# A change to a kernel

A Trainium2 kernel in raw Bass. Each change is traced through the code before it is run; then its result is given, and at the end why.

## The inputs

From the reference program:

~~~python
kernel_name = 'mk_prb_d2_jaxref_r8_19a2d9'
~~~

The reference program's inputs, by name, type and shape:

~~~text
L0_attn_x: float32 [8, 512, 128]
L0_attn_w_in: float32 [384, 128]
L0_attn_b_in: float32 [384]
L0_attn_w_out: float32 [128, 128]
L0_attn_b_out: float32 [128]
L0_ffn_weight_q: int8 [128, 128]
L0_ffn_weight_scale: float32 [128]
L0_ffn_bias: float32 [128]
L1_attn_Wk: float32 [128, 128]
L1_attn_bk: float32 [128]
L1_attn_Wq: float32 [128, 128]
L1_attn_bq: float32 [128]
L1_attn_Wv: float32 [128, 128]
L1_attn_bv: float32 [128]
L1_ffn_norm_scale: float32 [128]
L1_ffn_w_router: float32 [8, 128]
L1_ffn_w_up: float32 [8, 512, 128]
L1_ffn_w_down: float32 [8, 128, 256]
~~~

## The kernel

This version passes the check below. Parts that the changes do not touch are left out, as marked.

~~~python
from contextlib import ExitStack
import concourse.bass as bass
from concourse import mybir
F32 = mybir.dt.float32
BF16 = mybir.dt.bfloat16
I32 = mybir.dt.int32
U32 = mybir.dt.uint32
ALU = mybir.AluOpType
ACT = mybir.ActivationFunctionType
AX = mybir.AxisListType
P = 128
NB = 8
T = 512
NT = T // P
H = 16
HD = P // H
HG = 4
STEPS = H // HG
UNITS = 2 * NT
SLOTS = STEPS * UNITS
MAGIC = 12582912.0
NEG = -1e30
ONE_PAIR = 1.0 + 16256 / 2 ** 23
QTERMS = (0, 0, 0, 1, 1, 2)
KTERMS = (0, 1, 2, 0, 1, 0)
NTERM = len(QTERMS)
# ... lines 27 to 47 stand in the diff
    def sb(name, shape, dt=F32):
        return ctx.enter_context(nc.sbuf_tensor(name, shape, dt))
    def sem(name):
        return ctx.enter_context(nc.semaphore(name))
    w_in = sb("w_in", [P, 3 * P])
    w_out = sb("w_out", [P, P])
    wq8 = sb("wq8", [P, P // 4], mybir.dt.int32)
    wq = sb("wq", [P, P], BF16)
    b_col = sb("b_col", [P, 2])
    bq_col = sb("bq_col", [P, 1])
    bv_row = sb("bv_row", [P, P])
    ws_row = sb("ws_row", [P, P])
    bo_row = sb("bo_row", [P, P])
    fb_row = sb("fb_row", [P, P])
# ... lines 62 to 68 stand in the diff
    stats = sb("stats", [P, NT, 6])
    mv = sb("mv", [P, NT, 2])
    veps = sb("veps", [P, NT])
    rstd = sb("rstd", [P, NT])
    xn = sb("xn", [P, NT, P])
    amax = sb("amax", [P, NT])
    xscale = sb("xscale", [P, NT])
    xrec = sb("xrec", [P, NT])
    t1 = sb("t1", [P, NT, P])
    t2 = sb("t2", [P, NT, P])
    xq = sb("xq", [P, NT, P], BF16)
    xqT = sb("xqT", [P, T], BF16)
    base0 = sb("base0", [P, NT, P])
    base1 = sb("base1", [P, NT, P])
    ffn = sb("ffn", [P, NT, P])
    base2 = sb("base2", [P, NT, P])
    base_r = sb("base_r", [P, NT, P])
    xnT = [sb(f"xnT{i}", [P, T]) for i in range(2)]
    qf, kf, rq, rk = (sb(n, [P, T]) for n in ("qf", "kf", "rq", "rk"))
# ... lines 88 to 98 stand in the diff
    ctxn = sb("ctxn", [P, NT, P])
    ctxT = sb("ctxT", [P, T])
    x1s, dma_x1 = buf["x1s"], buf["x1_stored"]
    A = [ctx.enter_context(nc.psum_tensor(f"A{i}", [P, 512], F32)) for i in range(2)]
    SB = [ctx.enter_context(nc.psum_tensor(f"SB{i}", [P, 2, 512], F32)) for i in range(2)]
    PV = ctx.enter_context(nc.psum_tensor("PV", [P, 512], F32))
    misc = ctx.enter_context(nc.psum_tensor("misc", [P, 512], F32))
    early = [A[0], A[1]] + [SB[i][:, j, :] for i in range(2) for j in range(2)]
# ... lines 107 to 119 stand in the diff
     act_bq, act_xnT, act_xqT, act_qf, act_q1, act_q2, act_kf, act_k1, act_k2, act_exp, act_pv, act_mT, act_ctxT,
     pe_xnT, pe_q, pe_k, pe_xqT, pe_ffn, pe_v, pe_A, pe_B, pe_PV, pe_mT, pe_ctx, pe_ctxT, pe_out) = (
        s[n] for n in names)
    NCONST = 8
    MASKS = (1, 3, 5, 6)
    NMASK = MASKS[-1]
    def batches(eng, body):
        body(0, 0, True, False)
        with eng.Fori(0, (NB - 2) // 2) as i:
            body(2 * i + 1, 1, False, False)
# ... lines 130 to 133 left out
    def _(sp):
        def wait(sem, value):
            sp.wait_ge(sem, value)
            if not isinstance(value, int):
                sp.sem_inc(sp_passed)
# ... lines 139 to 141 left out
            sp.dma_start(xb[:], xv[g]).then_inc(dma_x, 16)
        def store_parts(g, which):
            tile, done, ready = ((qp, dma_pq, pool_q3), (kp, dma_pk, pool_k3))[which]
            wait(ready, g + 1)
            sp.dma_start(parts_dram[g, which].rearrange("s e t -> e s t"), tile[:]).then_inc(done, 16)
        def load_q(g, pg):
            wait(dma_pq, 16 * (g + 1))
            for par in range(2):
                for n, count, part in QRUNS:
                    r0 = 64 * par + HD * n
# ... lines 152 to 166 stand in the diff
            if not (isinstance(step, int) and step == 0):
# ... lines 168 to 175 stand in the diff
        sp.dma_start(wq8[:], wqT).then_inc(dma_w, 16)
        sp.dma_start(b_col[:], b_in[0:2 * P].rearrange("(c p) -> p c", p=P),
                     allow_slow_non_contiguous=True).then_inc(dma_w, 16)
        for row, src in ((bv_row, b_in[2 * P:3 * P]), (ws_row, wscale), (bo_row, b_out), (fb_row, fbias)):
            sp.dma_start(row[:], src.partition_broadcast(P)).then_inc(dma_w, 16)
        wait(pool_b0, 1)
        wait(dve_xn, NT)
# ... lines 183 to 191 stand in the diff
        store_parts(1, 0)
        store_parts(1, 1)
# ... lines 194 to 201 stand in the diff
                wait(pool_b0, b + 2)
                wait(dve_xn, NT * (b + 2))
                load_x((b + 2) % NB)
                if not first:
                    wait(pe_B, SLOTS * b)
                load_q(b + 1, o)
            place_max(STEPS * b + 1, 1, p)
            if not last:
                load_k(b + 1, o)
            if not first:
# ... lines 212 to 218 left out
            if not last:
# ... lines 220 to 222 left out
                wait(pool_b2, b + 3)
# ... lines 224 to 228 left out
        for dst, src in later:
            sp.dma_start(dst[:], src).then_inc(dma_later, 16)
# ... lines 231 to 235 left out
        wait(dma_stack, 16 * NLOAD * NB)
        wait(dma_later, 16 * (2 + len(later)))
    @block.gpsimd
    def _(pool):
        def wait(sem, value):
            pool.wait_ge(sem, value)
            if not isinstance(value, int):
                pool.sem_inc(pool_passed)
        pool.memset(ident[:], 0.0).then_inc(pool_const, 1)
        pool.memset(ident16[:], 0.0).then_inc(pool_const, 1)
        pool.memset(mask_lo, 0.0).then_inc(pool_const, 1)
        pool.memset(mask_hi, 0.0).then_inc(pool_const, 1)
        pool.memset(mhalf[:], -0.5).then_inc(pool_const, 1)
        wait(pool_const, 5)
# ... lines 250 to 264 stand in the diff
            wait(pool_ve, g + 1)
            pool.tensor_tensor(rstd[:], veps[:], mhalf[:], ALU.pow).then_inc(pool_rs, 1)
        def base_x(g):
            wait(dve_xn, NT * (g + 1))
            if not (isinstance(g, int) and g == 0):
                wait(pool_b1, g)
            pool.tensor_tensor(base0[:], xb[:], xn[:], ALU.add).then_inc(pool_b0, 1)
        def quant_scale(g):
            wait(dve_xr, g + 1)
            for i in range(NT):
                pool.tensor_scalar(t1[:, i, :], xn[:, i, :], xrec[:, i:i + 1], MAGIC, ALU.mult, ALU.add)\
                    .then_inc(pool_t1, 1)
        def quant_clip(g):
            wait(pool_t1, NT * (g + 1))
            pool.tensor_scalar(t2[:], t1[:], MAGIC - 128, MAGIC + 127, ALU.max, ALU.min).then_inc(pool_t2, 1)
        def quant_int(g):
            wait(pool_t2, g + 1)
            if not (isinstance(g, int) and g == 0):
                wait(pe_xqT, g)
            pool.tensor_scalar(xq[:], t2[:], MAGIC, None, ALU.subtract).then_inc(pool_xq, 1)
        def base_bias(g):
            wait(pool_b0, g + 1)
            pool.tensor_tensor(base1[:], base0[:], bsum_row[:].unsqueeze(1).to_broadcast([P, NT, P]), ALU.add)\
                .then_inc(pool_b1, 1)
        def base_ffn(g):
            wait(pool_b1, g + 1)
# ... lines 291 to 293 left out
            pool.tensor_tensor(base2[:], base1[:], ffn[:], ALU.add).then_inc(pool_b2, 1)
        def rest(g, which):
            full, tile, out, done, first_part, last_part, n = (
                (qf, qp, rq, pool_rq, act_q1, pool_q3, act_qf), (kf, kp, rk, pool_rk, act_k1, pool_k3, act_kf))[which]
            wait(n, g + 1)
            wait(first_part, g + 1)
            pool.tensor_tensor(out[:], full[:], tile[:, 0, :], ALU.subtract).then_inc(done, 1)
        def third(g, which):
            tile, r, done, second, last = ((qp, rq, pool_q3, act_q2, dma_pq), (kp, rk, pool_k3, act_k2, dma_pk))[which]
            wait(second, g + 1)
            if not (isinstance(g, int) and g == 0):
                wait(last, 16 * g)
            pool.tensor_tensor(tile[:, 2, :], r[:], tile[:, 1, :], ALU.subtract).then_inc(done, 1)
        def masks(b, hg, kt):
            wait(act_exp, SLOTS * b + UNITS * hg + 2 * kt + 2)
            if kt > 0:
                blk = Pb[:, kt, :, 0:P]
                pool.affine_select(out=blk, in_=blk, compare_op=ALU.is_ge, fill=0.0, base=0,
                                   pattern=[[0, HG], [1, P]], channel_multiplier=-1).then_inc(pool_mask, 1)
            if kt < NT - 1:
                w = window(kt)[1]
                blk = Pb[:, kt, :, w - P:w]
                pool.affine_select(out=blk, in_=blk, compare_op=ALU.is_ge, fill=0.0, base=0,
# ... lines 317 to 330 stand in the diff
        rest(1, 1)
        third(1, 0)
        third(1, 1)
        wait(dve_const, 2)
        base_bias(0)
        base_x(1)
        base_ffn(0)
# ... lines 338 to 344 stand in the diff
            g = b + 2
            for u in range(SLOTS):
                if not last:
                    if u == 8:
                        rstd_of(g)
                    if u == 14:
                        base_x(g)
                    if u == 16:
                        quant_scale(g)
                    if u == 18:
# ... lines 355 to 368 left out
                if u % 2 == 1:
                    masks(b, u // UNITS, (u % UNITS) // 2)
        batches(pool, body)
        for dst, value in ((buf["tri"], 1.0), (buf["ones"], 1.0), (buf["mhalf"], -0.5)):
            pool.memset(dst[:], value).then_inc(pool_later, 1)
        wait(pool_later, 3)
        pool.affine_select(out=buf["tri"][:], in_=buf["tri"][:], compare_op=ALU.is_gt, fill=0.0, base=0,
                           pattern=[[1, P]], channel_multiplier=-1).then_inc(pool_later, 1)
    @block.scalar
    def _(act):
        act.wait_ge(dma_w, 16 * NCONST)
        SC = float(HD) ** -0.5
        act.activation(bq_col[:], b_col[:, 0:1], ACT.Copy, scale=SC).then_inc(act_bq, 1)
        def evac_xnT(g, pg):
            act.wait_ge(pe_xnT, g + 1)
            act.activation(xnT[pg][:], misc[:], ACT.Copy).then_inc(act_xnT, 1)
        def evac_q(g):
# ... lines 386 to 388 left out
            else:
                act.wait_ge(pool_rq, g)
# ... lines 391 to 393 left out
        def evac_k(g):
            act.wait_ge(pe_k, g + 1)
            if not (isinstance(g, int) and g == 0):
                act.wait_ge(pool_rk, g)
                act.wait_ge(dma_pk, 16 * g)
            act.activation(kf[:], misc[:], ACT.Identity, bias=b_col[:, 1:2]).then_inc(act_kf, 1)
            act.activation(kp[:, 0, :], misc[:], ACT.Identity, bias=b_col[:, 1:2]).then_inc(act_k1, 1)
        def second(g, which):
            tile, r, need, done = ((qp, rq, pool_rq, act_q2), (kp, rk, pool_rk, act_k2))[which]
            act.wait_ge(need, g + 1)
            act.activation(tile[:, 1, :], r[:], ACT.Copy).then_inc(done, 1)
        def evac_xqT(g):
            act.wait_ge(pe_xqT, g + 1)
            act.activation(xqT[:], misc16, ACT.Copy).then_inc(act_xqT, 1)
        def evac_mT(step, hg):
# ... lines 409 to 415 stand in the diff
            act.wait_ge(pe_B, SLOTS * b + u + 1)
            if not (isinstance(b, int) and b == 0 and hg == 0) and half == 0:
                act.wait_ge(pe_PV, NT * (STEPS * b + hg - 1) + kt + 1)
            act.activation(Pb[:, kt, 2 * half:2 * half + 2, 0:w], SB[u % 2][:, :, 0:w], ACT.Exp).then_inc(act_exp, 1)
        def evac_pv(step, hg):
            act.wait_ge(pe_PV, NT * (step + 1))
            if hg == 0 and not (isinstance(step, int) and step == 0):
                act.wait_ge(pe_ctx, step)
            act.activation(cs[:, hg, :], PV[:], ACT.Copy).then_inc(act_pv, 1)
        def evac_ctxT(g):
            act.wait_ge(pe_ctxT, g + 1)
            act.activation(ctxT[:], misc[:], ACT.Copy).then_inc(act_ctxT, 1)
        evac_xnT(0, 0)
        evac_q(0)
        second(0, 0)
        evac_k(0)
        second(0, 1)
# ... lines 433 to 436 left out
        second(1, 0)
        second(1, 1)
        evac_mT(0, 0)
        evac_xqT(1)
        def body(b, p, first, last):
            for u in range(SLOTS):
# ... lines 443 to 449 left out
                if not last:
# ... lines 451 to 456 left out
                    if u == 23:
                        second(b + 2, 0)
                    if u == 24:
                        evac_xqT(b + 2)
                    if u == 25:
                        second(b + 2, 1)
# ... lines 463 to 466 left out
    def _(dve):
# ... lines 468 to 477 left out
        def norm(g, tiles):
            if 0 in tiles:
                dve.wait_ge(pool_rs, g + 1)
                if not (isinstance(g, int) and g == 0):
                    dve.wait_ge(pe_xnT, g)
                    dve.wait_ge(pool_t1, NT * g)
            for i in tiles:
                nc.vector.tensor_scalar(xn[:, i, :], xb[:, i, :], mv[:, i, 0:1], rstd[:, i:i + 1],
                                        ALU.subtract, ALU.mult).then_inc(dve_xn, 1)
        def absmax(g):
            dve.wait_ge(dve_xn, NT * (g + 1))
            nc.vector.tensor_reduce(amax[:], xn[:], AX.X, ALU.max, apply_absolute_value=True).then_inc(dve_amax, 1)
# ... lines 490 to 496 left out
        def ffn_out(g, tiles):
            if 0 in tiles:
                dve.wait_ge(pe_ffn, g + 1)
                if not (isinstance(g, int) and g == 0):
                    dve.wait_ge(pool_b2, g)
            for i in tiles:
                nc.vector.scalar_tensor_tensor(ffn[:, i, :], misc[:, i * P:(i + 1) * P], xscale[:, i:i + 1],
                                               ws_row[:], ALU.mult, ALU.mult).then_inc(dve_ffn, 1)
        def evac_v(g, pg):
            dve.wait_ge(pe_v, g + 1)
            if isinstance(g, int) and g == 0:
                dve.wait_ge(dve_const, 6)
            elif not (isinstance(g, int) and g == 1):
                dve.wait_ge(pe_PV, STEPS * NT * (g - 1))
            nc.vector.tensor_tensor(Va[pg][:, :, :, 0:HD], misc[:].rearrange("p (i h d) -> p i h d", i=NT, d=HD),
                                    bv_row[:].rearrange("p (h d) -> p h d", d=HD).unsqueeze(1)
# ... lines 513 to 532 stand in the diff
            nc.vector.reciprocal(rec[:, qb, :], v[:, :, HD:HD + 1].rearrange("p h w -> p (h w)")).then_inc(dve_rec, 1)
            dve.wait_ge(dve_rec, NT * g + qb + 1)
            nc.vector.tensor_tensor(ctxn[:, qb, :].rearrange("p (h d) -> p h d", d=HD), v[:, :, 0:HD],
                                    rec[:, qb, :].unsqueeze(2).to_broadcast([P, H, HD]), ALU.mult).then_inc(dve_ctx, 1)
        def out_x1(g):
            dve.wait_ge(pe_out, g + 1)
# ... lines 539 to 548 stand in the diff
        absmax(0)
        scales(0)
# ... lines 551 to 558 stand in the diff
        for va in Va:
            nc.vector.memset(va[:], 0.0).then_inc(dve_const, 1)
# ... lines 561 to 568 stand in the diff
        scales(1)
        for u in range(UNITS):
            maxima(0, u, 0, early)
        max_parts(0, 0)
        for u in range(UNITS // 2):
            maxima(1, u, 1, early)
        ffn_out(1, range(NT))
        def body(b, p, first, last):
            for u in range(SLOTS):
                hg = u // UNITS
                step = STEPS * b + hg
                if u == 2 and first:
                    max_parts(1, 1)
                for n, v in ahead(u, first):
                    if not (last and hg + n >= STEPS):
                        maxima(step + n, v, (hg + n) % 2)
                if u % UNITS == 1 and not (first and hg == 0) and not (last and hg == STEPS - 1):
                    max_parts(step + 1, (hg + 1) % 2)
# ... lines 587 to 608 left out
        for qb in range(NT):
            context(NB - 1, qb, (misc, A[0], A[1], PV)[qb])
        out_x1(NB - 1)
    @block.tensor
    def _(pe):
        def turn_xn(g, before):
            pe.wait_ge(dve_xn, NT * (g + 1))
            pe.wait_ge(*before)
            for i in range(NT):
                mm = nc.tensor.transpose(misc[:, i * P:(i + 1) * P], xn[:, i, :], ident[:])
            mm.then_inc(pe_xnT, 1)
# ... lines 620 to 624 left out
        def values(g, pg, before):
            pe.wait_ge(act_xnT, g + 1)
            pe.wait_ge(*before)
            for i in range(NT):
                mm = nc.tensor.matmul(misc[:, i * P:(i + 1) * P], xnT[pg][:, i * P:(i + 1) * P],
                                      w_in[:, 2 * P:3 * P], start=True, stop=True)
            mm.then_inc(pe_v, 1)
        def turn_xq(g, before):
            pe.wait_ge(pool_xq, g + 1)
            pe.wait_ge(*before)
            for i in range(NT):
                mm = nc.tensor.transpose(misc16[:, i * P:(i + 1) * P], xq[:, i, :], ident16[:])
            mm.then_inc(pe_xqT, 1)
        def ffn_mm(g, before):
            pe.wait_ge(act_xqT, g + 1)
            pe.wait_ge(*before)
            for i in range(NT):
                mm = nc.tensor.matmul(misc[:, i * P:(i + 1) * P], xqT[:, i * P:(i + 1) * P], wq[:],
# ... lines 643 to 669 stand in the diff
            if u % UNITS == 0:
                pe.wait_ge(dma_m, 32 * (STEPS * b + hg + 1))
            if not (isinstance(b, int) and b == 0 and u < 2):
                pe.wait_ge(act_exp, SLOTS * b + u - 1)
# ... lines 674 to 682 stand in the diff
            if kt == 0 and not (isinstance(step, int) and step == 0):
                pe.wait_ge(act_pv, step)
            lo, w = window(kt)
            for c in range(HG):
                mm = nc.tensor.matmul(PV[32 * c:32 * c + 32, lo:lo + w], Va[p][:, kt, HG * hg + c, :],
                                      Pb[:, kt, c, 0:w], start=kt == 0, stop=True, skip_group_check=True,
                                      tile_position=(0, 32 * c))
            mm.then_inc(pe_PV, 1)
        def turn_ctx(g, qb, bank, before):
            pe.wait_ge(act_pv, STEPS * (g + 1))
            pe.wait_ge(*before)
            for hg in range(STEPS):
                mm = nc.tensor.transpose(bank[:, hg * P:(hg + 1) * P], cs[:, hg, qb * P:(qb + 1) * P], ident[:])
            mm.then_inc(pe_ctx, 1)
        def turn_ctxn(g, before):
            pe.wait_ge(dve_ctx, NT * (g + 1))
            pe.wait_ge(*before)
            for qb in range(NT):
                mm = nc.tensor.transpose(misc[:, qb * P:(qb + 1) * P], ctxn[:, qb, :], ident[:])
            mm.then_inc(pe_ctxT, 1)
        def out_mm(g):
            pe.wait_ge(act_ctxT, g + 1)
            for i in range(NT):
# ... lines 706 to 712 stand in the diff
        project(0, 0, 0, pe_q, (act_xnT, 1))
        project(0, 0, 1, pe_k, (act_q1, 1))
        turn_xn(1, (act_k1, 1))
        project(1, 1, 0, pe_q, (act_xnT, 2))
        project(1, 1, 1, pe_k, (act_q1, 2))
        turn_xq(0, (act_k1, 2))
        pe.wait_ge(dve_const, 1)
        ffn_mm(0, (act_xqT, 1))
        values(0, 0, (dve_ffn, NT))
        pe.wait_ge(dma_stack, 16 * NLOAD)
# ... lines 723 to 725 left out
        for n in range(UNITS):
            piece(1, n, 1, 0, early)
            if n == 3:
                turn_xq(1, (act_mT, 1))
        ffn_mm(1, (act_xqT, 2))
        def body(b, p, first, last):
            o = 1 - p
            for u in range(SLOTS):
                hg, v = u // UNITS, u % UNITS
                step = STEPS * b + hg
                if not last and u == 2 * UNITS:
                    pe.wait_ge(dma_stack, 16 * NLOAD * (b + 2))
                scores(b, u, p)
                for k, unit in ahead(u, first):
                    if not (last and hg + k >= STEPS):
                        for n in (2 * unit, 2 * unit + 1):
                            piece(step + k, n, (hg + k) % STEPS, p if hg + k < STEPS else o)
# ... lines 743 to 746 left out
                elif u == 10:
                    turn_max(step + 1, 0, (dve_ctx, NT * (b - 1) + 3) if not first else (act_mT, step + 1))
# ... lines 749 to 752 left out
                if u == 3 and not last:
                    values(b + 1, o, (act_mT, STEPS * b + 2))
                if not first:
                    if u in (5, 7, 9, 11):
                        turn_ctx(b - 1, (u - 5) // 2, misc, {5: (dve_v, b + 2) if not last else (act_mT, STEPS * b + 2),
                                                       11: (act_mT, STEPS * b + 3)}
                                 .get(u, (dve_ctx, NT * (b - 1) + (u - 5) // 2)))
                    if u == 12:
                        turn_ctxn(b - 1, (act_mT, STEPS * b + 3))
                    if u == 14:
                        out_mm(b - 1)
                if not last:
                    if u == 16:
                        turn_xn(b + 2, (dve_x1, b) if not first else (act_mT, STEPS * b + 3))
                    if u == 20:
                        project(b + 2, p, 0, pe_q, (act_mT, STEPS * b + 4))
# ... lines 769 to 772 left out
                    if u == 28:
                        ffn_mm(b + 2, (act_mT, STEPS * b + 5))
                if v in (1, 3) and not (first and hg == 0):
                    attend(step - 1, (hg - 1) % STEPS, NT - 2 + v // 2, p if hg else o)
                elif v in (5, 7):
                    attend(step, hg, (v - 5) // 2, p)
# ... lines 779 to 781 left out
        for qb in range(NT):
            turn_ctx(NB - 1, qb, (misc, A[0], A[1], PV)[qb], (act_mT, STEPS * NB))
        turn_ctxn(NB - 1, (act_mT, STEPS * NB))
# ... lines 785 to 788 left out
TOKENS = NB * T
# ... lines 790 to 792 left out
def layer1_inputs(nc, ctx):
    def sb(name, shape, dt=F32):
        return ctx.enter_context(nc.sbuf_tensor("l1_" + name, shape, dt))
# ... lines 796 to 806 left out
def layer1(nc, ctx, x1, buf, xs, x2b, tab, w_up, w_dn, w_up_in, w_dn_in):
    def sb(name, shape, dt=F32):
        return ctx.enter_context(nc.sbuf_tensor(name, shape, dt))
    def sem(name):
        return ctx.enter_context(nc.semaphore(name))
# ... lines 812 to 835 left out
    base = [sb(f"l1_base{i}", [P, NT, P]) for i in range(2)]
    xnT = sb("l1_xnT", [P, T])
    qT = [sb(f"l1_qT{i}", [P, T]) for i in range(2)]
    kT = [sb(f"l1_kT{i}", [P, T]) for i in range(2)]
    v = [sb(f"l1_v{i}", [P, NT, P]) for i in range(2)]
    mneg = sb("l1_mneg", [P, NT])
# ... lines 842 to 844 left out
    pr = sb("l1_pr", [P, NT, T])
# ... lines 846 to 856 left out
    S = [sb(f"S{i}", [P, NE], BF16) for i in range(2)]
# ... lines 858 to 879 left out
    XV = ctx.enter_context(nc.psum_tensor("l1_XV", [P, 512], F32))
    QK = ctx.enter_context(nc.psum_tensor("l1_QK", [P, 512], F32))
    RT = ctx.enter_context(nc.psum_tensor("l1_RT", [P, 512], F32))
    OU = ctx.enter_context(nc.psum_tensor("l1_OU", [P, 512], F32))
    sp_passed, pool_passed, dve_passed = (sem("l1s_passed_" + n) for n in ("sp", "pool", "dve"))
    names = """x pad_hw const cdve ve rms_e inv base pay1 pay2 up sq xnT qT kT exp em bqs
# ... lines 886 to 889 left out
    pool_const, pool_ve, pool_me, pool_inv, pool_base = (s[n] for n in "const ve rms_e inv base".split())
# ... lines 891 to 910 left out
        def wait(sem, value):
            sp.wait_ge(sem, value)
            if not isinstance(value, int):
                sp.sem_inc(sp_passed)
# ... lines 915 to 935 left out
    def _(pool):
        def wait(sem, value):
            pool.wait_ge(sem, value)
            if not isinstance(value, int):
                pool.sem_inc(pool_passed)
        def root_0():
            wait(dve_ag, NT)
            pool.tensor_scalar(arg[:, 0, :], mv[:, :, 1], 1e-5, None, ALU.add).then_inc(pool_ve, 1)
            wait(pool_ve, 1)
            pool.tensor_tensor(inv[1][:, 0, :], arg[:, 0, :], mhalf[:], ALU.pow).then_inc(pool_inv, 1)
        def roots(g, pg):
# ... lines 947 to 949 left out
            pool.tensor_scalar(arg[:, 0, :], mv[:, :, 1], 1e-5, None, ALU.add).then_inc(pool_ve, 1)
            wait(pool_me, g + 1)
            wait(pool_ve, g + 2)
            pool.tensor_tensor(inv[pg][:], arg[:], mhalves[:], ALU.pow).then_inc(pool_inv, 1)
        def base_of(g, pg):
# ... lines 955 to 957 left out
            pool.tensor_tensor(base[pg][:], xb[pg][:], xn[pg][:], ALU.add).then_inc(pool_base, 1)
# ... lines 959 to 967 left out
        pool.memset(mhalves[:], -0.5).then_inc(pool_const, 1)
        pool.iota(iota8i[:], [[1, NE]], base=0, channel_multiplier=0).then_inc(pool_const, 1)
        pool.iota(dest_i[:], [[TOPK * P, NT], [1, TOPK]], base=0, channel_multiplier=TOPK).then_inc(pool_const, 1)
        pool.iota(tile_i[:], [[1, NTILES]], base=0, channel_multiplier=0).then_inc(pool_const, 1)
        pool.iota(nine_i[:], [[1, NE + 1]], base=0, channel_multiplier=0).then_inc(pool_const, 1)
        wait(pool_const, NCP)
# ... lines 974 to 981 left out
        for rows in dma_rows:
            wait(rows, 16 * TOPK * NT * NB // 2)
    @block.scalar
    def _(act):
        act.activation(bqs[:], bqc[:], ACT.Copy, scale=ISC).then_inc(act_bqs, 1)
# ... lines 987 to 991 left out
        def evac_xnT(g):
            act.wait_ge(pe_xnT, g + 1)
            act.activation(xnT[:], XV[:], ACT.Copy).then_inc(act_xnT, 1)
# ... lines 995 to 1004 left out
        def rows_of(g, pg, before):
            act.wait_ge(dma_rows[pg], 16 * TOPK * NT * before)
            act.wait_ge(pool_inv, g + 2)
            for i in range(NT):
                act.activation(pay[pg][:, 0, i, 0:P], xn[pg][:, i, :], ACT.Copy, scale=inv[pg][:, 1, i:i + 1])\
                    .then_inc(act_pay1, 1)
            act.wait_ge(act_pay1, NT * (g + 1))
            act.activation(pay[pg][:, 1, :, 0:P], pay[pg][:, 0, :, 0:P], ACT.Copy).then_inc(act_pay2, 1)
        def scale_up(g):
            act.wait_ge(dma_up, 16)
            w = w_up[:, bass.ds(g, 1), :].rearrange("p a d -> p (a d)")
            act.activation(w, w, ACT.Copy, scale=nsc[:, 0:1]).then_inc(act_up, 1)
# ... lines 1017 to 1023 left out
        def body(g, p, last, prior):
            if not last:
                evac_xnT(g + 1)
            for kt in range(NT):
                act.wait_ge(dve_max, NT * g + kt + 1)
                act.wait_ge(pe_out, g)
                act.wait_ge(dve_rec, NT * g)
                act.activation(pr[:, kt, :], Sb[kt][:], ACT.Exp, bias=mneg[:, kt:kt + 1],
                               accum_out=ssum[:, kt:kt + 1]).then_inc(act_exp, 1)
# ... lines 1033 to 1042 left out
    def _(dve):
        def stat(g, pg):
            if not (isinstance(g, int) and g < 2):
                dve.wait_ge(dma_x, 16 * (g - 1))
            if not (isinstance(g, int) and g == 0):
                dve.wait_ge(pool_ve, g)
# ... lines 1049 to 1055 left out
        def norm_of(g, pg):
# ... lines 1057 to 1059 left out
            for i in range(NT):
                nc.vector.tensor_scalar(xn[pg][:, i, :], xb[pg][:, i, :], mv[:, i, 0:1], inv[1 - pg][:, 0, i:i + 1],
                                        ALU.subtract, ALU.mult).then_inc(dve_xn, 1)
# ... lines 1063 to 1066 left out
        def route_a(g, pg):
# ... lines 1068 to 1087 left out
            step(nc.vector.tensor_tensor(dm[:], mx[:, :, 1], mx[:, :, 0], ALU.subtract))
# ... lines 1089 to 1096 left out
        def route_b(g, p):
# ... lines 1098 to 1108 left out
            step(nc.vector.tensor_reduce(posf[:], prod[:], AX.X, ALU.add))
            step(nc.vector.tensor_copy(pos[p][:], posf[:]), False)
            step(nc.vector.tensor_reduce(msum[:], M[p][:].rearrange("p i e -> p e i"), AX.X, ALU.add))
            step(nc.vector.tensor_tensor(S[1 - p][:], S[p][:], msum[:], ALU.add), False)
            step(nc.vector.tensor_scalar(dest[:], dest[:], float(TOPK * T), None, ALU.add))
# ... lines 1114 to 1127 left out
        dve.wait_ge(pool_const, NCP)
        nc.vector.tensor_copy(iota8[:], iota8i[:]).then_inc(dve_const, 1)
        nc.vector.tensor_scalar(ebase[:], iota8i[:], float(CAP), None, ALU.mult).then_inc(dve_const, 1)
        nc.vector.tensor_scalar(dest[:], dest_i[:], -float(TOPK * T), None, ALU.add).then_inc(dve_const, 1)
# ... lines 1132 to 1142 left out
        def step(ins, wait=True):
# ... lines 1144 to 1152 left out
        def body(g, p, last, prior):
# ... lines 1154 to 1157 left out
            for kt in range(NT):
                dve.wait_ge(pe_S, NT * g + kt + 1)
                dve.wait_ge(act_exp, NT * g)
                nc.vector.tensor_reduce(mneg[:, kt:kt + 1], Sb[kt][:], AX.X, ALU.max, negate=True)\
# ... lines 1162 to 1165 left out
            for kt in range(NT):
                dve.wait_ge(act_exp, NT * g + kt + 1)
                dve.wait_ge(pe_out, g)
                nc.vector.reciprocal(srec[:, kt:kt + 1], ssum[:, kt:kt + 1]).then_inc(dve_rec, 1)
                dve.wait_ge(dve_rec, NT * g + kt + 1)
                dve.wait_ge(dve_v, g + 1)
                nc.vector.tensor_scalar(vs[:, kt, :], v[p][:, kt, :], srec[:, kt:kt + 1], ISC, ALU.mult, ALU.mult)\
# ... lines 1173 to 1180 left out
            nc.vector.tensor_tensor(x2b[:, bass.ds(g * NT, NT), :], OU[:].rearrange("p (i d) -> p i d", i=NT),
                                    base[p][:], ALU.add).then_inc(dve_out, 1)
        batches(dve, body)
        step(nc.vector.tensor_scalar(nt_a[:], cnt[:], 1.0 / P, (P - 1) / P - (P - 1) / (2 * P), ALU.mult, ALU.add))
        step(nc.vector.tensor_scalar(nt_f[:], nt_a[:], MAGIC, MAGIC, ALU.add, ALU.subtract))
        step(nc.vector.tensor_tensor(cprod[:], upto[:], nt_f[0:1, :].unsqueeze(1).to_broadcast([1, NE, NE]), ALU.mult))
        step(nc.vector.tensor_reduce(cum[:], cprod[:], AX.X, ALU.add))
        step(nc.vector.tensor_tensor(cx[:], cum[:], nt_f[0:1, :], ALU.subtract))
# ... lines 1189 to 1192 left out
        step(nc.vector.tensor_reduce(et[:], le[:], AX.X, ALU.add))
# ... lines 1194 to 1196 left out
        step(nc.vector.tensor_reduce(bt[:], pv9[:], AX.X, ALU.add))
# ... lines 1198 to 1201 left out
    def _(pe):
        def turn(g, pg):
            pe.wait_ge(dve_xn, NT * (g + 1))
            pe.wait_ge(dve_v, g)
            for i in range(NT):
                mm = nc.tensor.transpose(XV[:, i * P:(i + 1) * P], xn[pg][:, i, :], ident[:])
            mm.then_inc(pe_xnT, 1)
        def rank(g, p, last):
# ... lines 1210 to 1212 left out
            for i in range(NT):
# ... lines 1214 to 1217 left out
                mm = nc.tensor.matmul(out, ones[:], S[p][:], start=False, stop=True)
            mm.then_inc(pe_rank, 1)
# ... lines 1220 to 1231 left out
        def values(g):
            for i in range(NT):
                mm = nc.tensor.matmul(XV[:, i * P:(i + 1) * P], xnT[:, i * P:(i + 1) * P], wv[:],
                                      start=True, stop=True)
            mm.then_inc(pe_v, 1)
        def router(g):
            if not (isinstance(g, int) and g == 0):
                pe.wait_ge(dve_rb, RB * (g - 1) + 1)
            for i in range(NT):
                mm = nc.tensor.matmul(RT[:, i * NE:(i + 1) * NE], xnT[:, i * P:(i + 1) * P], wrs[:],
                                      start=True, stop=True)
            mm.then_inc(pe_r, 1)
# ... lines 1244 to 1249 left out
        def body(g, p, last, prior):
# ... lines 1251 to 1257 left out
            for kt in range(NT):
                nc.tensor.matmul(Sb[kt][:], kT[p][:, kt * P:(kt + 1) * P], qT[p][:], start=True, stop=True)\
# ... lines 1260 to 1269 left out
            for i in range(NT):
                for kt in range(NT):
                    mm = nc.tensor.matmul(OU[:, i * P:(i + 1) * P], pr[:, kt, i * P:(i + 1) * P], vs[:, kt, :],
                                          start=kt == 0, stop=kt == NT - 1)
            mm.then_inc(pe_out, 1)
        batches(pe, body)
def experts(nc, ctx, xs, yk, w_up, w_dn, tab, ident):
    def sb(name, shape, dt=F32):
        return ctx.enter_context(nc.sbuf_tensor(name, shape, dt))
    def sem(name):
        return ctx.enter_context(nc.semaphore(name))
    R = 8
# ... lines 1282 to 1289 left out
    HT = [ctx.enter_context(nc.psum_tensor(f"HT{i}", [P, 512], F32)) for i in range(2)]
    DN = [ctx.enter_context(nc.psum_tensor(f"DN{i}", [P, 512], F32)) for i in range(2)]
# ... lines 1292 to 1308 left out
        def wait(sem, value):
            sp.wait_ge(sem, value)
            if not isinstance(value, int):
                sp.sem_inc(sp_passed)
# ... lines 1313 to 1323 left out
        def wait(sem, value):
            pool.wait_ge(sem, value)
            if not isinstance(value, int):
                pool.sem_inc(pool_passed)
# ... lines 1328 to 1338 left out
    def _(act):
        def evac_xT(t, r):
            act.wait_ge(pe_xT, t + 1)
            act.activation(xT[r % 2][:], XT[r % 2][:, 0:P], ACT.Copy).then_inc(act_xT, 1)
        def evac_y(t, r):
            act.wait_ge(pe_dn, t + 1)
            act.activation(y[r][:], DN[r % 2][:, 0:P], ACT.Copy).then_inc(act_y, 1)
# ... lines 1346 to 1380 left out
    def _(pe):
# ... lines 1382 to 1386 left out
        def turn_h(t, r, some):
# ... lines 1388 to 1390 left out
            for j in range(2):
                mm = nc.tensor.transpose(HT[r % 2][:, j * P:(j + 1) * P], h[r % 2][:, j * P:(j + 1) * P], ident[:])
            mm.then_inc(pe_hT, 1)
        def down(t, r, some, e):
# ... lines 1395 to 1397 left out
            for j in range(2):
                mm = nc.tensor.matmul(DN[r % 2][:, 0:P], hT[r % 2][:, j * P:(j + 1) * P],
                                      w_dn[:, bass.ds(e * 2 + j, 1), :].rearrange("p a d -> p (a d)"),
                                      start=j == 0, stop=j == 1)
            mm.then_inc(pe_dn, 1)
# ... lines 1403 to 1433 left out
def combine(nc, ctx, yk, x2b, out):
# ... lines 1435 to 1438 left out
    added, done, stored = (ctx.enter_context(nc.semaphore("cb_" + n)) for n in ("added", "done", "stored"))
# ... lines 1440 to 1459 left out
def build(nc, x, w_inT, b_in, w_outT, b_out, wqT, wscale, fbias, WqT, bq, WkT, bk, WvT, bv, nscale, wrT,
          w_up_in, w_dn_in, out):
    x1 = nc.dram_tensor("x1_dram", [NB, T, P], F32).ap()
    xs = nc.dram_tensor("expert_rows", [NE * CAP + P, ROW], F32).ap()
    yk = nc.dram_tensor("results", [TOKENS * TOPK, P], F32).ap()
    with ExitStack() as outer:
        def sb(name, shape, dt=F32):
            return outer.enter_context(nc.sbuf_tensor(name, shape, dt))
        buf = layer1_inputs(nc, outer)
        column = {"bqc": bq, "bkc": bk, "nsc": nscale}
        later = [(buf[n], src) for n, src in (("wq", WqT), ("wk", WkT), ("wv", WvT), ("wr", wrT))]
        later += [(buf[n], column[n].rearrange("(p a) -> p a", a=1)) for n in column]
        later += [(buf[n], src.partition_broadcast(P)) for n, src in (("bvr", bv),)]
# ... lines 1473 to 1484 left out
def by_parity(w):
    import numpy as np
    qk = w[:2 * P].reshape((2, H // 2, 2, HD) + w.shape[1:])
    return np.concatenate([np.moveaxis(qk, 1, 3).reshape((2 * P,) + w.shape[1:]), w[2 * P:]])
def kernel(**inputs):
# ... lines 1490 to 1493 left out
    arrays = {
        "x": a["L0_attn_x"], "w_inT": by_parity(a["L0_attn_w_in"]).T, "b_in": by_parity(a["L0_attn_b_in"]),
        "w_outT": a["L0_attn_w_out"].T, "b_out": a["L0_attn_b_out"],
        "wqT": np.ascontiguousarray(a["L0_ffn_weight_q"].T).view(np.int32), "wscale": a["L0_ffn_weight_scale"], "fbias": a["L0_ffn_bias"],
        "WqT": a["L1_attn_Wq"].T, "bq": a["L1_attn_bq"], "WkT": a["L1_attn_Wk"].T, "bk": a["L1_attn_bk"],
        "WvT": a["L1_attn_Wv"].T, "bv": a["L1_attn_bv"],
        "nscale": a["L1_ffn_norm_scale"], "wrT": a["L1_ffn_w_router"].T,
# ... lines 1501 to 1507 left out
    args.append(nc.dram_tensor("out", [NB, T, P], F32, kind="ExternalOutput").ap())
# ... lines 1509 to 1511 left out
~~~

## The check

Each version is built for the chip and then run in the instruction-level simulator with its race detector on. The run must end, and the outputs must be finite and agree with the reference within bounds. A version can fail by a data race, a semaphore race, a deadlock, NaN or inf, wrong values, a read of memory that it has not written, or a refusal by the build. The simulator fills memory that was never written with NaN and refuses most reads of bytes that still belong to an earlier tile. The race detector takes semaphore waits and drains, with what follows from them, as order. Queue order serves between TensorE's matmuls and transposes, except in the row-tile case below; on another engine it does not order a compute instruction's write after an earlier compute instruction's read, whatever the distance. It also counts as data races, when nothing orders them, two engines on one PSUM bank and 32-partition quadrant, reads included; two matmuls from different row tiles of one tiling mode into one bank and quadrant; and two Pool instructions in which different Q7 cores both read or both write the same 16 partitions, the cores being counted from each operand's start partition. A wait on an engine's compute instruction covers its earlier compute instructions. Most reads of SBUF or PSUM bytes last written under another tensor's name are refused, padding included.

## Change 1, to the kernel above

~~~diff
--- before.py
+++ after.py
@@ -27,21 +27,26 @@
 MROW = NTERM * HD
 QRUNS = ((0, 3, 0), (3, 2, 1), (5, 1, 2))
 KRUNS = ((0, 3), (3, 2), (5, 1))
-NLOAD = 2 * (len(QRUNS) + len(KRUNS) + 1)
+NLOAD = 2 * (len(QRUNS) + len(KRUNS))
+HROW = MROW + 2
+HP = P // 2
+NQ = T // HP
+SUBS = ((0, 2), (1, 3), (7, 4), (6, 5))
 def window(t):
     lo, hi = max(0, t - 1), min(NT, t + 2)
     return lo * P, (hi - lo) * P
+def reach(s):
+    lo, hi = max(0, HP * s - P), min(T, HP * s + HP + P)
+    return lo, hi - lo
 def piece_of(k):
-    short, j = k % 2 == 0, k // 2
-    return ((0, NT - 1) if short else (1, NT - 2))[j // HG], j % HG
+    u, second = k // 2, k % 2
+    return SUBS[u // 2][second], u % 2
 def bank_of(step, n, banks):
     return banks[n % 2 if len(banks) == 2 else (2 * UNITS * step + n) % len(banks)]
 def ahead(u, first):
     if first and u < UNITS // 2:
         return [(1 + u // 2, v) for v in ((4, 5), (6, 7), (0, 1), (2, 3))[u]]
     return [(2, u % UNITS)]
-def k_slot(h):
-    return h % 2 * (H // 2) + h // 2
 def layer0(nc, ctx, x, w_inT, b_in, w_outT, b_out, wqT, wscale, fbias, x1_dram, buf, later):
     parts_dram = nc.dram_tensor("parts_dram", [NB + 1, 2, 3, P, T], BF16).ap()
     base_dram = nc.dram_tensor("base_dram", [NB + 1, P, NT, P], F32).ap()
@@ -62,7 +67,7 @@
     bsum_row = sb("bsum_row", [P, P])
     ident = buf["ident"]
     ident16 = sb("ident16", [P, P], BF16)
-    mask = sb("mask", [P, 2, P], BF16)
+    mask = sb("mask", [P, 2, HP], BF16)
     mask_lo, mask_hi = mask[:, 0, :], mask[:, 1, :]
     mhalf = sb("mhalf", [P, NT])
     xb = sb("xb", [P, NT, P])
@@ -88,11 +93,11 @@
     qp = sb("qp", [P, 3, T], BF16)
     kp = sb("kp", [P, 3, T], BF16)
     Qs = [sb(f"Qs{i}", [P, H // 2, T], BF16) for i in range(2)]
-    Ks = [sb(f"Ks{i}", [P, H, T], BF16) for i in range(2)]
+    Ks = [sb(f"Ks{i}", [P, H // 2, T], BF16) for i in range(2)]
     Va = [sb(f"Va{i}", [P, NT, H, 32]) for i in range(2)]
-    mneg = sb("mneg", [P, 2, NT * HG])
-    mp = sb("mp", [P, 2, NT, 8], BF16)
-    mT = sb("mT", [8, 2, T], BF16)
+    mneg = sb("mneg", [P, 2, 2 * NQ])
+    mp = sb("mp", [P, 2, 4 * NQ], BF16)
+    mT = sb("mT", [4 * NQ, 2, P], BF16)
     Pb = sb("Pb", [P, NT, HG, 3 * P])
     cs = sb("cs", [P, HG, T])
     rec = sb("rec", [P, NT, H])
@@ -107,13 +112,13 @@
     misc16 = misc[:, 0:256].bitcast(BF16)
     sp_passed, pool_passed, dve_passed = sem("sp_passed"), sem("pool_passed"), sem("dve_passed")
     names = """dma_w dma_x dma_base_r dma_base_w dma_pq dma_pk dma_stack dma_m dma_later pool_later
-    pool_const pool_fill dve_fill pool_rs pool_ve pool_t1 pool_t2 pool_xq pool_b0 pool_b1 pool_b2 pool_rq pool_q3 pool_rk pool_k3
+    pool_const pool_fill pool_rs pool_ve pool_t1 pool_t2 pool_xq pool_b0 pool_b1 pool_b2 pool_rq pool_q3 pool_rk pool_k3
     pool_mask dve_const dve_bn dve_ag dve_xn dve_amax dve_xs dve_xr dve_ffn dve_max dve_mp dve_v dve_rec dve_ctx dve_x1
     act_bq act_xnT act_xqT act_qf act_q1 act_q2 act_kf act_k1 act_k2 act_exp act_pv act_mT act_ctxT
     pe_xnT pe_q pe_k pe_xqT pe_ffn pe_v pe_A pe_B pe_PV pe_mT pe_ctx pe_ctxT pe_out""".split()
     s = {n: sem(n) for n in names}
     (dma_w, dma_x, dma_base_r, dma_base_w, dma_pq, dma_pk, dma_stack, dma_m, dma_later, pool_later,
-     pool_const, pool_fill, dve_fill, pool_rs, pool_ve, pool_t1, pool_t2, pool_xq, pool_b0, pool_b1, pool_b2,
+     pool_const, pool_fill, pool_rs, pool_ve, pool_t1, pool_t2, pool_xq, pool_b0, pool_b1, pool_b2,
      pool_rq, pool_q3, pool_rk, pool_k3,
      pool_mask, dve_const, dve_bn, dve_ag, dve_xn, dve_amax, dve_xs, dve_xr, dve_ffn, dve_max, dve_mp, dve_v,
      dve_rec, dve_ctx, dve_x1,
@@ -152,15 +157,13 @@
                     src = parts_dram[g, 0, part].rearrange("(b d a) t -> b d (a t)", b=2, d=HD)[par]
                     sp.dma_start(Qs[pg][r0:r0 + count * HD, :, :].rearrange("r a t -> r (a t)"),
                                  src.unsqueeze(0).to_broadcast([count, HD, H // 2 * T])).then_inc(dma_stack, 16)
-                r0 = 64 * par + MROW
-                sp.dma_start(Qs[pg][r0:r0 + 2, :, :], Qs[pg][r0 + 2:r0 + 4, :, :]).then_inc(dma_stack, 16)
         def load_k(g, pg):
             wait(dma_pk, 16 * (g + 1))
             for par in range(2):
                 for n, count in KRUNS:
                     r0 = 64 * par + HD * n
                     src = parts_dram[g, 1].rearrange("s (b d a) t -> b s d (a t)", b=2, d=HD)[par, 0:count]
-                    heads = Ks[pg][r0:r0 + count * HD, par * H // 2:(par + 1) * H // 2, :]
+                    heads = Ks[pg][r0:r0 + count * HD, :, :]
                     sp.dma_start(heads.rearrange("r a t -> r (a t)"), src).then_inc(dma_stack, 16)
         def place_max(step, hg, pg):
             wait(act_mT, step + 1)
@@ -168,8 +171,8 @@
                 wait(dma_m, 32 * step)
             for par in range(2):
                 r0 = 64 * par + MROW
-                sp.dma_start(Qs[pg][r0:r0 + 2, 2 * hg:2 * hg + 2, :],
-                             mT[4 * par:4 * par + 4, hg % 2, :]).then_inc(dma_m, 16)
+                sp.dma_start(Qs[pg][r0:r0 + 2, 2 * hg:2 * hg + 2, :].rearrange("r a (s q) -> r (a s) q", q=HP),
+                             mT[:, hg % 2, HP * par:HP * par + HP]).then_inc(dma_m, 16)
         sp.dma_start(xb[:], xv[0]).then_inc(dma_x, 16)
         sp.dma_start(w_in[:], w_inT).then_inc(dma_w, 16)
         sp.dma_start(w_out[:], w_outT).then_inc(dma_w, 16)
@@ -183,9 +186,8 @@
         load_x(1)
         store_parts(0, 0)
         store_parts(0, 1)
+        load_q(0, 0)
         wait(pool_fill, 1)
-        load_q(0, 0)
-        wait(dve_fill, 2)
         load_k(0, 0)
         wait(pool_b2, 1)
         sp.dma_start(base_dram[0], base2[:]).then_inc(dma_base_w, 16)
@@ -194,8 +196,7 @@
         place_max(0, 0, 0)
         wait(pool_b2, 2)
         sp.dma_start(base_dram[1], base2[:]).then_inc(dma_base_w, 16)
-        wait(pool_fill, 4)
-        wait(dve_fill, 4)
+        wait(pool_fill, 2)
         def body(b, p, first, last):
             o = 1 - p
             if not last:
@@ -250,15 +251,16 @@
         for m in (ident, ident16):
             pool.affine_select(out=m[:], in_=m[:], compare_op=ALU.not_equal, fill=1.0, base=0,
                                pattern=[[-1, P]], channel_multiplier=1).then_inc(pool_const, 1)
-        pool.affine_select(out=mask_lo, in_=mask_lo, compare_op=ALU.is_ge, fill=NEG, base=0,
-                           pattern=[[1, P]], channel_multiplier=-1).then_inc(pool_const, 1)
-        pool.affine_select(out=mask_hi, in_=mask_hi, compare_op=ALU.is_ge, fill=NEG, base=0,
-                           pattern=[[-1, P]], channel_multiplier=1).then_inc(pool_const, 1)
-        def fill_q(i):
-            pool.memset(Qs[i][:].bitcast(F32), 0.0).then_inc(pool_fill, 1)
-        def fill_k(i):
-            pool.memset(Ks[i][:].bitcast(F32), ONE_PAIR).then_inc(pool_fill, 1)
-        fill_q(0)
+        for half in range(2):
+            wait(pool_const, 7 + 2 * half)
+            rows = slice(HP * half, HP * half + HP)
+            pool.affine_select(out=mask_lo[rows], in_=mask_lo[rows], compare_op=ALU.is_ge, fill=NEG, base=0,
+                               pattern=[[1, HP]], channel_multiplier=-1).then_inc(pool_const, 1)
+            pool.affine_select(out=mask_hi[rows], in_=mask_hi[rows], compare_op=ALU.is_ge, fill=NEG, base=0,
+                               pattern=[[-1, HP]], channel_multiplier=1).then_inc(pool_const, 1)
+        wait(pool_const, 11)
+        for ks in Ks:
+            pool.memset(ks[:].bitcast(F32), ONE_PAIR).then_inc(pool_fill, 1)
         def rstd_of(g):
             wait(dve_ag, NT * (g + 1))
             pool.tensor_scalar(veps[:], mv[:, :, 1], 1e-5, None, ALU.add).then_inc(pool_ve, 1)
@@ -317,14 +319,12 @@
                                    pattern=[[0, HG], [-1, P]], channel_multiplier=1).then_inc(pool_mask, 1)
         rstd_of(0)
         base_x(0)
-        fill_k(0)
         quant_scale(0)
         rest(0, 0)
         third(0, 0)
         rest(0, 1)
         rstd_of(1)
         third(0, 1)
-        fill_k(1)
         quant_clip(0)
         quant_int(0)
         rest(1, 0)
@@ -338,7 +338,6 @@
         quant_scale(1)
         quant_clip(1)
         quant_int(1)
-        fill_q(1)
         base_bias(1)
         base_ffn(1)
         def body(b, p, first, last):
@@ -409,7 +408,7 @@
             act.wait_ge(pe_mT, step + 1)
             if not (isinstance(step, int) and step < 2):
                 act.wait_ge(dma_m, 32 * (step - 1))
-            act.activation(mT[:, hg % 2, :], misc16[0:8, :], ACT.Copy).then_inc(act_mT, 1)
+            act.activation(mT[:, hg % 2, :], misc16[0:4 * NQ, 0:P], ACT.Copy).then_inc(act_mT, 1)
         def exp(b, u):
             hg, kt, half = u // UNITS, (u % UNITS) // 2, u % 2
             w = window(kt)[1]
@@ -513,20 +512,19 @@
                                     .to_broadcast([P, NT, H, HD]), ALU.add).then_inc(dve_v, 1)
         def maxima(step, u, par, banks=A):
             for n in (2 * u, 2 * u + 1):
-                qb, h = piece_of(n)
+                s, a = piece_of(n)
                 dve.wait_ge(pe_A, 16 * step + n + 1)
-                nc.vector.tensor_reduce(mneg[:, par, qb * HG + h:qb * HG + h + 1],
-                                        bank_of(step, n, banks)[:, 0:window(qb)[1]], AX.X, ALU.max,
+                nc.vector.tensor_reduce(mneg[:, par, a * NQ + s:a * NQ + s + 1],
+                                        bank_of(step, n, banks)[:, 0:reach(s)[1]], AX.X, ALU.max,
                                         negate=True).then_inc(dve_max, 1)
         def max_parts(step, par):
             dve.wait_ge(dve_max, 16 * (step + 1))
             if not (isinstance(step, int) and step < 2):
                 dve.wait_ge(pe_mT, step - 1)
-            src = mneg[:, par, :].rearrange("p (q a b) -> p q b a", a=2, b=2)
-            dst = mp[:, par, :, :].rearrange("p q (b s a) -> p q b s a", b=2, s=2)
-            nc.vector.tensor_copy(dst[:, :, :, 0, :], src).then_inc(dve_mp, 1)
+            upper, lower = mp[:, par, 0:2 * NQ], mp[:, par, 2 * NQ:4 * NQ]
+            nc.vector.tensor_copy(upper, mneg[:, par, :]).then_inc(dve_mp, 1)
             dve.wait_ge(dve_mp, 2 * step + 1)
-            nc.vector.tensor_tensor(dst[:, :, :, 1, :], src, dst[:, :, :, 0, :], ALU.subtract).then_inc(dve_mp, 1)
+            nc.vector.tensor_tensor(lower, mneg[:, par, :], upper, ALU.subtract).then_inc(dve_mp, 1)
         def context(g, qb, bank):
             v = bank[:].rearrange("p (h w) -> p h w", w=32)
             dve.wait_ge(pe_ctx, NT * g + qb + 1)
@@ -539,10 +537,6 @@
             dve.wait_ge(dma_base_r, 16 * (g + 1))
             nc.vector.tensor_tensor(x1s[:].rearrange("p i d -> p (i d)"), misc[:],
                                     base_r[:].rearrange("p i d -> p (i d)"), ALU.add).then_inc(dve_x1, 1)
-        def clear_k(i):
-            for par in range(2):
-                heads = slice(H // 2, H) if par == 0 else slice(0, H // 2)
-                nc.vector.memset(Ks[i][64 * par:64 * par + 64, heads, :].bitcast(F32), 0.0).then_inc(dve_fill, 1)
         bn(0, range(NT))
         ag(0)
         norm(0, range(NT))
@@ -551,8 +545,6 @@
         dve.wait_ge(dma_w, 16 * NCONST)
         nc.vector.tensor_copy(wq[:], wq8[:].bitcast(mybir.dt.int8)).then_inc(dve_const, 1)
         nc.vector.tensor_tensor(bsum_row[:], bo_row[:], fb_row[:], ALU.add).then_inc(dve_const, 1)
-        dve.wait_ge(pool_fill, 2)
-        clear_k(0)
         bn(1, range(NT))
         ag(1)
         norm(1, range(NT))
@@ -561,8 +553,6 @@
         dve.wait_ge(dve_const, 4)
         for va in Va:
             nc.vector.memset(va[:, :, :, HD:HD + 1], 1.0).then_inc(dve_const, 1)
-        dve.wait_ge(pool_fill, 3)
-        clear_k(1)
         ffn_out(0, range(NT))
         evac_v(0, 0)
         absmax(1)
@@ -643,27 +633,27 @@
                                       start=True, stop=True)
             mm.then_inc(pe_ffn, 1)
         def piece(step, n, hgs, pg, banks=A):
-            qb, h = piece_of(n)
-            h += HG * hgs
-            lo, w = window(qb)
+            s, a = piece_of(n)
+            a += 2 * hgs
+            lo, w = reach(s)
             idx = 16 * step + n
             if not (isinstance(step, int) and idx < len(banks)):
                 pe.wait_ge(dve_max, idx - len(banks) + 1)
             out = bank_of(step, n, banks)
-            nc.tensor.matmul(out[:, 0:w], Qs[pg][:, h // 2, qb * P:(qb + 1) * P], Ks[pg][:, k_slot(h), lo:lo + w],
-                             start=True, stop=True)
-            if 0 < qb < NT - 1:
-                ends, masks = out[:, 0:4 * P].rearrange("p (n w) -> p n w", w=2 * P)[:, :, 0:P], mask[:]
+            if 1 < s < NQ - 2:
+                ends, masks = out[:, 0:4 * P].rearrange("p (n w) -> p n w", w=2 * P)[:, :, 0:HP], mask[:]
             else:
-                ends, masks = (out[:, w - P:w], mask_hi) if qb == 0 else (out[:, 0:P], mask_lo)
-            mm = nc.tensor.matmul(ends, ident16[:], masks, start=False, stop=True, skip_group_check=True)
+                ends, masks = (out[:, w - HP:w], mask_hi) if s < 2 else (out[:, 0:HP], mask_lo)
+            nc.tensor.matmul(ends, ident16[:], masks, start=True, stop=True, skip_group_check=True)
+            for r0 in (0, HP):
+                mm = nc.tensor.matmul(out[r0:r0 + HP, 0:w], Qs[pg][r0:r0 + MROW, a, HP * s:HP * s + HP],
+                                      Ks[pg][r0:r0 + MROW, a, lo:lo + w], start=False, stop=True,
+                                      skip_group_check=True)
             mm.then_inc(pe_A, 1)
         def turn_max(step, par, before):
             pe.wait_ge(dve_mp, 2 * (step + 1))
             pe.wait_ge(*before)
-            for qb in range(NT):
-                mm = nc.tensor.transpose(misc16[0:8, qb * P:(qb + 1) * P], mp[:, par, qb, :], ident16[:])
-            mm.then_inc(pe_mT, 1)
+            nc.tensor.transpose(misc16[0:4 * NQ, 0:P], mp[:, par, :], ident16[:]).then_inc(pe_mT, 1)
         def scores(b, u, p):
             hg, kt, half = u // UNITS, (u % UNITS) // 2, u % 2
             lo, w = window(kt)
@@ -674,9 +664,9 @@
             else:
                 pe.wait_ge(dve_max, 3 * UNITS - 2 + 2 * u)
             for j in range(2):
-                h = HG * hg + 2 * half + j
-                mm = nc.tensor.matmul(SB[u % 2][:, j, 0:w], Ks[p][:, k_slot(h), kt * P:(kt + 1) * P],
-                                      Qs[p][:, h // 2, lo:lo + w], start=True, stop=True)
+                rows, a = slice(HP * j, HP * j + HROW), 2 * hg + half
+                mm = nc.tensor.matmul(SB[u % 2][:, j, 0:w], Ks[p][rows, a, kt * P:(kt + 1) * P],
+                                      Qs[p][rows, a, lo:lo + w], start=True, stop=True)
             mm.then_inc(pe_B, 1)
         def attend(step, hg, kt, p):
             pe.wait_ge(pool_mask, NMASK * step + MASKS[kt])
@@ -706,7 +696,7 @@
                 mm = nc.tensor.matmul(misc[:, i * P:(i + 1) * P], ctxT[:, i * P:(i + 1) * P], w_out[:],
                                       start=True, stop=True)
             mm.then_inc(pe_out, 1)
-        pe.wait_ge(pool_const, 9)
+        pe.wait_ge(pool_const, 11)
         pe.wait_ge(dma_w, 16 * NCONST)
         pe.wait_ge(dve_const, 1)
         turn_xn(0, (dve_xn, NT))
~~~

### Trace

1. Hunks in order.
- NLOAD loses its +1. HROW, HP, NQ, SUBS and `reach` are new. `piece_of` gives (s, a), and `k_slot` goes.
- `mask` is [128,2,64], Ks [128,8,512], mneg [128,2,16], mp [128,2,32], mT [32,2,128].
- `dve_fill` goes.
- `load_q` loses its row copy, `load_k` writes all slots, and `place_max` is reshaped.
- SP's fill waits change. Pool builds the masks in halves and memsets only Ks. `fill_q`, `fill_k` and `clear_k` go.
- `evac_mT`, `maxima`, `max_parts`, `piece`, `turn_max`, `scores` and PE's `pool_const` wait change.

2. Constants. HD=8, MROW=48, HROW=50, HP=64, NQ=8. NLOAD=2*(3+3)=12, and `load_q` plus `load_k` issue 6+6 DMAs, so `pe.wait_ge(dma_stack, 16 * NLOAD)` equals the full count. Could batch 1's loads fill batch 0's count? They are issued after `place_max(0, 0, 0)`, which waits on act_mT, behind PE's wait. They cannot.

3. Mask build on Pool. Five memsets and two identity selects give 7. Half 0 waits 7 and raises the count to 9, half 1 waits 9 and raises it to 11, then `wait(pool_const, 11)`. In half 1 the operand starts at partition 64, so cores 0 to 3 serve partitions that cores 4 to 7 wrote in the memset. The waits before and after order both handovers, as the Trainium skill asks when a different Q7 core touches the partitions. PE waits 11. With the channel counted from the operand's start, mask_lo keeps j>=r and mask_hi keeps j<=r in both halves. The Trainium skill does not say how this select counts its channel; the check counts cores from that start.

4. Mask geometry. s=0: lo 0, w 192, mask_hi on 128..191. s=1: w 256, mask_hi on 192..255. s=2..5: w 320, and the [n, 256] view picks 0..63 and 256..319, the two ends. s=6: lo 256, w 256, mask_lo at 0..63. s=7: lo 320, w 192, mask_lo. Each keeps |q-k|<=128. For s=2, lo=0 and q=128+r, so j>=r is right. Geometry holds.

5. Do the written bits survive the new order? The mask matmul has `start=True` on 128 output partitions, so it clears the whole bank in four quadrants and sets bits only at the ends. The data matmuls have `start=False`: they add at the ends and overwrite elsewhere. The Trainium skill describes exactly that per quadrant and column. The reduce reads 0:w, all written by data.

6. Row tiles in `piece`. r0=0 reads partitions 0..47 and writes 0..63; r0=64 reads 64..111 and writes 64..127. The two row tiles meet the bank in different quadrants, so that conflict does not arise. The mask matmul uses K=128, a different tiling mode from 64 rows, while the conflict counted is between row tiles of one mode. Its queue order before a 64-row matmul is less directly stated; this is the main residual doubt. The next piece in a bank waits on `dve_max`, so no older data matmul is still open. Starts 0 and 64 are legal tile positions on both axes.

7. Row tiles in `scores`. j=0 reads rows 0..49 into bank j=0, j=1 reads 64..113 into bank j=1. Separate banks, and reuse of SB[u%2] waits on act_exp. Only the last matmul increments; the Trainium skill states that MATMULs complete in program order across tiles, so that increment covers both. Head h=4hg+2half+j has slot h//2=2hg+half and parity j, which matches the old mapping.

8. Who writes the read rows? Qs has no fill now. Rows 0..23, 24..39 and 40..47 come from QRUNS, rows 48 and 49 from `place_max`; rows 50..63 are in no operand. Pieces read 48 rows only, so the deleted row copy, which reset the maxima, is not needed. Ks rows 48 and 49 hold ONE_PAIR, bits 0x3F803F80, two bf16 ones, and `load_k` leaves them. SP waits pool_fill 1 before `load_k(0, 0)` and 2 before the body; PE's dma_stack wait follows transitively.

9. Maxima layout. pieces n=0..15: u=n//2, s=SUBS[u//2][n%2], a=u%2, so n=0 is (0,0), n=2 is (0,1), n=15 is (5,1): all 16 pairs. Column a*8+s of mneg is written. mp puts the upper part at 0..15 and the lower at 16..31; the transpose gives row 16r+8a+s, column 64par+q. `place_max` destination [2, 16, 64] runs r, (a s), q, and (a s) merges as step 64 because 8*64=512. Source [32, 64] has the same order and count 2048. The old form also paired four rows with [2,2,512], so differing ranks are accepted. Values land right.

10. Transpose operands: [128,32] bf16 into misc16[0:32, 0:128], unit step and even run, ACT copies the same range into mT. One pe_mT increment per call remains. It stays in quadrant 0, as the old 0:8 did, with the same waits.

11. Waits that left with the removed blocks. DVE's `pool_fill, 2` also implied that `base_x(0)` had read xn. Is `norm(1)` now a race on xn? It waits `pool_t1` at NT, and `quant_scale(0)` follows `base_x(0)` on Pool, so the read is covered. `ag(1)` overwrites mv: `norm(0)` reads are covered by `absmax(0)` waiting dve_xn, Pool's read by pool_rs. `scales(1)` over xscale: `evac_v(0, 0)` waits pe_v, and PE's `values(0, 0, (dve_ffn, NT))` came after ffn_out(0). The xrec read precedes pool_t1. The body of `scales` is left out.

12. SP's lost waits. `load_x` still waits pool_b0 and dve_xn at the next value; `load_q(b + 1, o)` waits `pe_B` at SLOTS*b, so the previous batch's scores are done with Qs[o] and, later in the queue, Ks[o] and rows 48 and 49. No wait on dve_fill remains in the printed lines, and pool_fill's top wait of 2 equals its two memsets. No cycle shows.

13. mneg and mp reuse. max_parts(step) runs in the block before maxima(step+2); its second instruction is covered by PE's dve_mp wait before `turn_max`, then pe_A. mp waits pe_mT at step-1.

14. Weighing. No printed line gives a certain fault. The riskiest new access is the pair of 64-row data matmuls accumulating onto the full-array mask matmul in one bank; `out[r0:r0 + HP, 0:w]` keeps the two row tiles in separate quadrants, and `start=True` on the mask clears the bits. The forecast is a pass, with that cross-mode order and the half-mask channel origin as the remaining doubts.

Verdict before the run: it passes the check (chance of passing: 80 in 100).

### Result

The version passed the check. It also gave the right result on a Trainium2 chip.

## Why change 1 passed

A near version failed with a data race:

~~~text
RaceCondition: Serialization hazard (Pool instruction with Q7 core 4 reading SBUF partitions 64-79 then Pool instruction with Q7 core 0 reading SBUF partitions 64-79): the earlier instruction is Pool instruction #12 and engine Pool is only synchronized with Pool instructions through #9 when the current instruction issues; two Q7 cores both reading, or both writing, the same 16 SBUF partitions at the same time can corrupt data and hang the Pool engine (seen on trn2 hardware). Make the Pool engine wait for the earlier instruction's completion before it issues the current one.
Earlier instruction:
[cut]
~~~

From that version to this one:

~~~diff
--- before.py
+++ after.py
@@ -253,4 +253,5 @@
                                pattern=[[-1, P]], channel_multiplier=1).then_inc(pool_const, 1)
         for half in range(2):
+            wait(pool_const, 7 + 2 * half)
             rows = slice(HP * half, HP * half + HP)
             pool.affine_select(out=mask_lo[rows], in_=mask_lo[rows], compare_op=ALU.is_ge, fill=NEG, base=0,
@@ -258,4 +259,5 @@
             pool.affine_select(out=mask_hi[rows], in_=mask_hi[rows], compare_op=ALU.is_ge, fill=NEG, base=0,
                                pattern=[[-1, HP]], channel_multiplier=1).then_inc(pool_const, 1)
+        wait(pool_const, 11)
         for ks in Ks:
             pool.memset(ks[:].bitcast(F32), ONE_PAIR).then_inc(pool_fill, 1)
~~~

The fragile place is the half-built masks on Pool. The identity selects `out=m[:]` start at partition 0, so core 4 reads partitions 64-79. The half 1 selects use `rows` starting at 64, and cores are counted from the operand's start, so core 0 reads 64-79. The tensors differ, so no data dependency orders the two; `wait(pool_const, 7 + 2 * half)` does. The five memsets and two identity selects give 7, and each half adds 2.

The near version lacked that wait. Its message reports core 4 and then core 0 reading 64-79, with Pool synchronized only through #9 while the earlier instruction is #12. The pair is likely an identity select and a half 1 mask select: memsets read nothing, and half 0 touches only partitions 0-63. The deciding rule comes from the message and the stated check: two Q7 cores must not both read, or both write, the same 16 partitions unordered.

`wait(pool_const, 11)` orders the half 1 writes before the full `ks` memset, where core 4 would write 64-79; dropping it alone was not run. Before the change, the mask selects covered all partitions from start 0, so each partition kept its core. The passing run and the chip run cover this version.

The trace in hindsight. The forecast was right. Step 3 decided it: it found the half 1 start at 64 and counted 7, 9 and 11 correctly. It named the wrong partner, though: partitions "that cores 4 to 7 wrote in the memset". Those memsets were already closed by `wait(pool_const, 5)`; the near run's clash was between two reads, likely with an identity select. Its "as the Trainium skill asks when a different Q7 core touches the partitions" is false: the skill's page "GPSIMD Engine Reference" asks for a wait when a Pool instruction reads what another core wrote in the preceding one. The read-read rule is the message's.

The pass shows, for this version, that step 6's cross-mode order and the half-mask channel origin do not fail the check. Step 11 left `scales` unseen.

To carry over. When a Pool operation is split by partitions so that an operand starts above 0, recount which Q7 core serves each 16 partitions and check for a completion wait against earlier and later Pool instructions, even on unrelated tensors.
